# A change to a kernel

A Trainium2 kernel in Tile for eight cores. Each change is traced through the code before it is run; then its result is given, and at the end why.

## The inputs

From the reference program:

~~~python
kernel_name = 'mk_seq_postln_d1_jaxref_r4_c9b5e2'
~~~

The reference program's inputs, by name, type and shape, before any split over the cores:

~~~text
L0_attn_x: bfloat16 [8, 2048, 256]
L0_attn_Wq: bfloat16 [256, 256]
L0_attn_bq: bfloat16 [256]
L0_attn_Wk: bfloat16 [256, 256]
L0_attn_bk: bfloat16 [256]
L0_attn_Wv: bfloat16 [256, 256]
L0_attn_bv: bfloat16 [256]
L0_attn_Wo: bfloat16 [256, 256]
L0_attn_bo: bfloat16 [256]
L0_attn_rw: bfloat16 [16, 16, 64]
L0_ffn_Wg: bfloat16 [256, 1024]
L0_ffn_bg: bfloat16 [1024]
L0_ffn_Wu: bfloat16 [256, 1024]
L0_ffn_bu: bfloat16 [1024]
L0_ffn_Wd: bfloat16 [1024, 256]
L0_ffn_bd: bfloat16 [256]
L0_ffn_Wq: bfloat16 [256, 512]
L0_ffn_keys: bfloat16 [4, 64, 2, 64]
L0_ffn_down_embed: bfloat16 [1024, 256]
L0_ffn_up_embed: bfloat16 [1024, 256]
~~~

## The kernel

This version passes the check below.

~~~python
import concourse.bass as bass
import concourse.tile as tile
from concourse import mybir
from concourse.masks import make_identity
F32 = mybir.dt.float32
BF16 = mybir.dt.bfloat16
I32 = mybir.dt.int32
ALU = mybir.AluOpType
ACTF = mybir.ActivationFunctionType
AX = mybir.AxisListType
def input_shard_spec():
    return {"L0_attn_x": (("core_a", "core_b", "hbm"), None, None)}
def kernel(tc: tile.TileContext, ins: dict, outs: list) -> None:
    nc = tc.nc
    out = outs[0][:]
    x_in = ins["L0_attn_x"][:]
    A = lambda n: ins["L0_attn_" + n][:]
    Fi = lambda n: ins["L0_ffn_" + n][:]
    V, S, P, T = nc.vector, nc.scalar, nc.gpsimd, nc.tensor
    EPS = 1e-6
    LNEPS = 1e-5
    from contextlib import ExitStack
    with ExitStack() as st:
        pool = lambda name, bufs: st.enter_context(tc.sbuf_pool(name=name, bufs=bufs))
        psum = lambda name, bufs: st.enter_context(tc.psum_pool(name=name, bufs=bufs))
        cp = pool("const", 1)
        px = pool("px", 3)
        p2 = pool("p2", 2)
        pa_st = ExitStack()
        pa = pa_st.enter_context(tc.sbuf_pool(name="pa", bufs=1))
        pa3 = pa_st.enter_context(tc.sbuf_pool(name="pa3", bufs=3))
        ps_mm = psum("ps_mm", 4)
        ps_y = psum("ps_y", 1)
        ps_sm = psum("ps_sm", 2)
        ps_g = psum("ps_g", 1)
        MM = lambda: ps_mm.tile([128, 512], F32, name="mm", tag="mm")
        SM = lambda shape, dt, name: ps_sm.tile(shape, dt, name=name, tag="sm")
        Y2 = lambda: ps_y.tile([128, 512], F32, name="yy2", tag="yy2")
        warm = cp.tile([128, 1], F32, name="warm")
        P.memset(warm[:], 0.0)
        warm2 = cp.tile([128, 1], F32, name="warm2")
        S.activation(out=warm2[:], in_=warm[:], func=ACTF.Silu)
        wz = cp.tile([128, 128], BF16, name="wz")
        V.memset(wz[:], 0.0)
        wp_ = ps_y.tile([128, 512], F32, name="yy2", tag="yy2")
        for _ in range(22):
            T.matmul(wp_[:, 0:128], wz[:], wz[:], start=True, stop=True)
        x_sb = pa.tile([128, 4, 256], BF16, name="x_sb")
        xT = cp.tile([128, 2, 2048], BF16, name="xT")
        xv = x_in[0].rearrange("(t p) d -> p t d", p=128)
        wk = cp.tile([128, 2, 256], BF16, name="wk")
        wv = cp.tile([128, 2, 256], BF16, name="wv")
        wq = cp.tile([128, 2, 256], BF16, name="wq")
        wo = cp.tile([128, 2, 256], BF16, name="wo")
        rwl = pa.tile([128, 2, 64], BF16, name="rwl")
        brow = cp.tile([128, 2, 256], BF16, name="brow")
        bcol_in = pa.tile([32, 128], BF16, name="bcol_in")
        bk_in = pa.tile([2, 128], BF16, name="bk_in")
        wg = cp.tile([128, 2, 1024], BF16, name="wg")
        wu = cp.tile([128, 2, 1024], BF16, name="wu")
        de = cp.tile([128, 8, 256], BF16, name="de")
        ue = cp.tile([128, 8, 256], BF16, name="ue")
        wd = cp.tile([128, 8, 256], BF16, name="wd")
        wfq = pa.tile([128, 2, 4, 2, 64], BF16, name="wfq")
        keys = pa.tile([128, 2, 128], BF16, name="keys")
        ident = cp.tile([128, 128], BF16, name="ident")
        make_identity(nc, ident[:])
        bvb = pa.tile([128, 256], BF16, name="bvb")
        cen = cp.tile([128, 2, 256], BF16, name="cen")
        P.memset(cen[:], -1.0 / 256)
        for dc in range(2):
            V.tensor_tensor(out=cen[:, dc, dc * 128:dc * 128 + 128], in0=cen[:, dc, dc * 128:dc * 128 + 128],
                            in1=ident[:], op=ALU.add)
        V.memset(brow[:], 0.0)
        w2 = lambda a: a.rearrange("(c p) e -> p c e", p=128)
        vec = lambda a: a.rearrange("(c p) -> c p", p=128)
        ld = nc.sync.dma_start
        ld2 = nc.scalar.dma_start
        def xt_load(b):
            for dc in range(2):
                ld(out=xT[:, dc, b * 512:b * 512 + 512], in_=x_in[0, b * 512:b * 512 + 512, dc * 128:dc * 128 + 128],
                   transpose=True)
        ld(out=x_sb[:, 0:4, :], in_=xv[:, 0:4, :])
        ld2(out=wk[:], in_=w2(A("Wk")))
        ld(out=bk_in[:], in_=vec(A("bk")))
        ld2(out=bcol_in[16:18, :], in_=vec(A("bq")))
        ld(out=wv[:], in_=w2(A("Wv")))
        xt_load(1)
        ld2(out=rwl[:], in_=A("rw").rearrange("(c h) e f -> (h e) c f", c=2))
        ld2(out=bcol_in[0:8, :], in_=vec(Fi("bg")))
        ld2(out=bcol_in[8:16, :], in_=vec(Fi("bu")))
        xt_load(2)
        ld(out=wq[:], in_=w2(A("Wq")))
        xt_load(3)
        ld(out=bvb[:], in_=A("bv").partition_broadcast(128))
        ld(out=wo[:], in_=w2(A("Wo")))
        ld(out=brow[0:1, 0, :], in_=A("bo").unsqueeze(0))
        ld(out=brow[0:1, 1, :], in_=Fi("bd").unsqueeze(0))
        ld(out=keys[:], in_=w2(Fi("keys").rearrange("h k p n -> (h k) (p n)")))
        for dc in range(2):
            src = Fi("Wq")[dc * 128:(dc + 1) * 128, :].rearrange("d (p h n) -> d p h n", p=2, h=4)
            for pp in range(2):
                ld(out=wfq[:, dc, :, pp, :], in_=src[:, pp])
        ld(out=de[:], in_=w2(Fi("down_embed")))
        ld(out=wg[:], in_=w2(Fi("Wg")))
        ld(out=wu[:], in_=w2(Fi("Wu")))
        ld(out=wd[:], in_=w2(Fi("Wd")))
        ld(out=ue[:], in_=w2(Fi("up_embed")))
        hm_i = cp.tile([128, 8], I32, name="hm_i")
        P.iota(hm_i[:], [[-16, 8]], base=0, channel_multiplier=1)
        hm1 = cp.tile([128, 8], BF16, name="hm1")
        hm = cp.tile([128, 8], BF16, name="hm")
        V.tensor_scalar(out=hm1[:], in0=hm_i[:], scalar1=0.0, scalar2=None, op0=ALU.is_ge)
        V.scalar_tensor_tensor(out=hm[:], in0=hm_i[:], scalar=15.0, in1=hm1[:], op0=ALU.is_le, op1=ALU.mult)
        rwb = cp.tile([128, 2, 8, 64], BF16, name="rwb")
        rwf = rwb[:].rearrange("p c h f -> p c (h f)")
        ones0 = cp.tile([128, 128], BF16, name="ones0")
        P.memset(ones0[:], 0.0)
        P.memset(ones0[0:1, :], 1.0)
        epsc = cp.tile([128, 128], BF16, name="epsc")
        P.memset(epsc[:], EPS)
        kvm = cp.tile([128, 8, 34], BF16, name="kvm")
        P.memset(kvm[:], 0.0)
        P.memset(kvm[0:64, :, 0:16], 1.0)
        P.memset(kvm[0:64, :, 32:33], 1.0)
        P.memset(kvm[64:128, :, 16:32], 1.0)
        P.memset(kvm[64:128, :, 33:34], 1.0)
        kio = cp.tile([128, 512], I32, name="kio")
        P.iota(kio[:], [[0, 8], [1, 64]], base=0, channel_multiplier=0)
        iotaJ = cp.tile([128, 128, 2], BF16, name="iotaJ")
        P.iota(iotaJ[:], [[1, 128], [0, 2]], base=0, channel_multiplier=0, allow_small_or_imprecise_dtypes=True)
        mhalf = cp.tile([128, 4], F32, name="mhalf")
        P.memset(mhalf[:], -0.5)
        iota8 = cp.tile([128, 8, 32], BF16, name="iota8")
        P.iota(iota8[:], [[1, 8], [0, 32]], base=0, channel_multiplier=0, allow_small_or_imprecise_dtypes=True)
        tokm = cp.tile([128, 4, 32], BF16, name="tokm")
        P.memset(tokm[:], 0.0)
        for q in range(4):
            P.memset(tokm[32 * q:32 * q + 32, q, :], 1.0)
        BG = lambda c: bcol[:, c:c + 1]
        BU = lambda c: bcol[:, 8 + c:9 + c]
        BQ = lambda m: bcol[:, 16 + m:17 + m]
        BK = lambda m: bkcol[:, m:m + 1]
        vext = pa.tile([128, 16, 8, 34], BF16, name="vext")
        P.memset(vext[:, :, :, 32:34], 1.0)
        kvm2 = cp.tile([128, 8, 34], BF16, name="kvm2")
        P.memset(kvm2[:, :, 32:34], 0.0)
        epsn = cp.tile([128, 8, 2], BF16, name="epsn")
        P.memset(epsn[:], 1.0 / 128)
        fold = pa.tile([128, 8, 128], F32, name="fold")
        def centre(w, n):
            h = 128
            P.tensor_tensor(out=fold[:, 0:n, 0:h], in0=w[:, :, 0:h], in1=w[:, :, h:2 * h], op=ALU.add)
            while h > 1:
                h //= 2
                P.tensor_tensor(out=fold[:, 0:n, 0:h], in0=fold[:, 0:n, 0:h], in1=fold[:, 0:n, h:2 * h], op=ALU.add)
            mu = cp.tile([128, n, 1], F32, name="mu%d" % len(mus))
            P.tensor_scalar(out=mu[:], in0=fold[:, 0:n, 0:1], scalar1=-1.0 / 256, scalar2=None, op0=ALU.mult)
            mus.append(lambda c0=0, c1=n: P.tensor_tensor(
                out=w[:, c0:c1], in0=w[:, c0:c1], in1=mu[:, c0:c1].to_broadcast([128, c1 - c0, 256]), op=ALU.add))
        mus = []
        centre(wo, 2)
        mus[0]()
        centre(brow, 2)
        mus[1]()
        centre(wd, 8)
        centre(ue, 8)
        bcol = cp.tile([128, 18], F32, name="bcol")
        bkcol = cp.tile([128, 2], F32, name="bkcol")
        kvx = ps_g.tile([128, 8, 34], F32, name="kvx", tag="g")
        deT = cp.tile([128, 2, 1024], BF16, name="deT")
        keyT = cp.tile([128, 2, 128], BF16, name="keyT")
        wfqT = cp.tile([128, 4, 256], BF16, name="wfqT")
        wsim = cp.tile([128, 2, 512], BF16, name="wsim")
        kvb = cp.tile([128, 8, 34], BF16, name="kvb")
        dp = st.enter_context(tc.tile_pool(name="land", bufs=1, space=bass.MemoryType.DRAM))
        every = [dp.tile([8, 128, 1024], BF16, name="every0"), dp.tile([8, 128, 512], BF16, name="every1")]
        lastland = [cp.tile([128, 8, 256], BF16, name="ll%d" % t) for t in range(4)]
        ET = mybir.EngineType
        qTs, qps = {}, {}
        def q_chunks(b, PS=None, dve=()):
            bs = slice(b * 512, b * 512 + 512)
            def qT_piece(m):
                if m == 0:
                    qTs[b] = p2.tile([128, 2, 512], BF16, name="qT")
                    qps[b] = p2.tile([128, 8, 512], BF16, name="qp")
                pp = (PS or MM)()
                for dc in range(2):
                    T.matmul(pp[:], wq[:, dc, m * 128:m * 128 + 128], xT[:, dc, bs], start=dc == 0, stop=dc == 1)
                S.activation(out=qTs[b][:, m, :], in_=pp[:], func=ACTF.Identity, bias=BQ(m), scale=1.0)
            def qp_piece(pr):
                m, r = pr // 4, pr % 4
                pp = (PS or MM)()
                T.matmul(pp[:], rwf[:, m, r * 128:r * 128 + 128], qTs[b][:, m, :], start=True, stop=True)
                if pr in dve:
                    V.tensor_scalar(out=qps[b][:, pr, :], in0=pp[:], scalar1=0.0, scalar2=None, op0=ALU.max)
                else:
                    S.activation(out=qps[b][:, pr, :], in_=pp[:], func=ACTF.Relu)
            return [lambda m=m: qT_piece(m) for m in range(2)] + [lambda p=p: qp_piece(p) for p in range(8)]
        def x_transpose(b):
            bs = slice(b * 512, b * 512 + 512)
            tp = SM([128, 2, 512], BF16, "tp")
            for t in range(4):
                for dc in range(2):
                    T.transpose(tp[:, dc, t * 128:t * 128 + 128], x_sb[:, 4 * b + t, dc * 128:dc * 128 + 128], ident[:])
            if b == 0:
                for dc in range(2):
                    V.tensor_copy(out=xT[:, dc, bs], in_=tp[:, dc])
            else:
                S.copy(out=xT[:, :, bs], in_=tp[:])
        kTs = {}
        def k_proj(b, m):
            bs = slice(b * 512, b * 512 + 512)
            if m == 0:
                kTs[b] = pa.tile([128, 2, 512], BF16, name="kT%d" % (b % 2))
            pp = MM()
            for dc in range(2):
                T.matmul(pp[:], wk[:, dc, m * 128:m * 128 + 128], xT[:, dc, bs], start=dc == 0, stop=dc == 1)
            S.activation(out=kTs[b][:, m, :], in_=pp[:], func=ACTF.Identity, bias=BK(m), scale=1.0)
        def v_pair(tt0):
            vp = Y2()
            for u in range(2):
                for dc in range(2):
                    T.matmul(vp[:, u * 256:u * 256 + 256], xT[:, dc, (tt0 + u) * 128:(tt0 + u) * 128 + 128], wv[:, dc, :],
                             start=dc == 0, stop=dc == 1)
            S.activation(out=vext[:, tt0:tt0 + 2, :, 0:32].rearrange("p t a b -> p (t a) b"),
                         in_=vp[:].rearrange("p (a b) -> p a b", b=32), func=ACTF.Copy)
        kpts = {}
        def k_feat(tt):
            b, t = tt // 4, tt % 4
            kpts[tt] = pa3.tile([128, 2, 4, 128], BF16, name="kpt")
            for m in range(2):
                pp = MM()
                T.matmul(pp[:], kTs[b][:, m, t * 128:t * 128 + 128], rwf[:, m, :], start=True, stop=True)
                V.tensor_scalar(out=kpts[tt][:, m].rearrange("p r f -> p (r f)"), in0=pp[:], scalar1=0.0, scalar2=EPS,
                                op0=ALU.max, op1=ALU.add)
        def kv_acc(tt):
            for pr in range(8):
                T.matmul(kvx[:, pr, :], kpts[tt][:, pr // 4, pr % 4, :], vext[:, tt, pr, :],
                         start=(tt == 0 and pr == 0), stop=tt == 15, skip_group_check=True)
        def wsim_part(dc, pp):
            wp = MM()
            for h in range(4):
                T.matmul(wp[:, h * 64:h * 64 + 64], wfqT[pp * 64:pp * 64 + 64, h, dc * 128:dc * 128 + 128],
                         keyT[pp * 64:pp * 64 + 64, h // 2, (h % 2) * 64:(h % 2) * 64 + 64], start=True, stop=True)
            (V.tensor_copy if dc else S.copy)(out=wsim[:, dc, pp * 256:pp * 256 + 256], in_=wp[:, 0:256])
        def deT_part(dc, half):
            tp = ps_mm.tile([128, 4, 128], BF16, name="tp2", tag="mm")
            for c in range(4):
                T.transpose(tp[:, c, :], de[:, half * 4 + c, dc * 128:dc * 128 + 128], ident[:])
            V.tensor_copy(out=deT[:, dc, half * 512:half * 512 + 512], in_=tp[:].rearrange("p a b -> p (a b)"))
        with tc.manual_schedule(engines={ET.PE, ET.Activation, ET.DVE}):
            x_transpose(0)
            bct = SM([128, 32], BF16, "bct")
            T.transpose(bct[:, 0:2], bk_in[:], ident[0:2, 0:2])
            V.tensor_copy(out=bkcol[:], in_=bct[:, 0:2])
            k_proj(0, 0)
            k_proj(0, 1)
            for c in range(2):
                V.tensor_tensor(out=rwb[:, c], in0=rwl[:, c].unsqueeze(1).to_broadcast([128, 8, 64]),
                                in1=hm[:].unsqueeze(2).to_broadcast([128, 8, 64]), op=ALU.mult)
            q0 = q_chunks(0, lambda: SM([128, 512], F32, "qps"))
            for tt in range(16):
                b = tt // 4
                if tt % 2 == 0:
                    v_pair(tt)
                if b < 3:
                    if tt % 4 == 2:
                        k_proj(b + 1, 0)
                    elif tt % 4 == 3:
                        k_proj(b + 1, 1)
                    elif tt == 4:
                        bct = SM([128, 32], BF16, "bct")
                        T.transpose(bct[:, 0:18], bcol_in[0:18, :], ident[0:18, 0:18])
                        V.tensor_copy(out=bcol[:], in_=bct[:, 0:18])
                        q0.pop(0)()
                    elif tt == 8:
                        q0.pop(0)()
                else:
                    q0.pop(0)()
                k_feat(tt)
                if b == 3:
                    q0.pop(0)()
                if tt >= 2:
                    kv_acc(tt - 2)
            V.tensor_tensor(out=kvm2[:, :, 0:32], in0=bvb[:].rearrange("p (a b) -> p a b", b=32), in1=kvm[:, :, 0:32],
                            op=ALU.mult)
            kv_acc(14)
            tp = SM([128, 2, 128], BF16, "tp3")
            for c in range(2):
                T.transpose(tp[:, c, :], keys[:, c, :], ident[:])
            S.copy(out=keyT[:], in_=tp[:])
            kv_acc(15)
            t1 = pa.tile([128, 8, 34], F32, name="t1")
            V.tensor_tensor(out=t1[:], in0=kvm2[:], in1=kvx[:, :, 32:33].to_broadcast([128, 8, 34]), op=ALU.mult)
            kvf = pa.tile([128, 8, 34], F32, name="kvf")
            V.tensor_tensor(out=kvf[:], in0=kvx[:], in1=kvm[:], op=ALU.mult)
            V.tensor_tensor(out=kvb[:], in0=kvf[:], in1=t1[:], op=ALU.add)
            tp = SM([128, 4, 256], BF16, "tp4")
            for h in range(4):
                for dc in range(2):
                    T.transpose(tp[:, h, dc * 128:dc * 128 + 128], wfq[:, dc, h].rearrange("d p n -> d (p n)"), ident[:])
            S.copy(out=wfqT[:], in_=tp[:])
        pa_st.close()
        p3 = st.enter_context(tc.sbuf_pool(name="p3", bufs=3, reuse_waits="tile"))
        p4 = st.enter_context(tc.sbuf_pool(name="p4", bufs=4, reuse_waits="tile"))
        p5 = st.enter_context(tc.sbuf_pool(name="p5", bufs=2, reuse_waits="tile"))
        def ln_stats(yp):
            sq = p3.tile([128, 256], BF16, name="sq")
            ss = p3.tile([128, 1], F32, name="ss")
            S.activation(out=sq[:], in_=yp, func=ACTF.Square, accum_out=ss[:])
            rs = p3.tile([128, 1], F32, name="rs")
            P.tensor_scalar(out=rs[:], in0=ss[:], scalar1=1.0 / 256, scalar2=LNEPS, op0=ALU.mult, op1=ALU.add)
            P.tensor_tensor(out=rs[:], in0=rs[:], in1=mhalf[:, 0:1], op=ALU.pow)
            return rs[:]
        def ln_pair(b, ts):
            B = blk[b]
            mv = p3.tile([128, 2, 2], F32, name="mvp")
            for i, t in enumerate(ts):
                bst = p3.tile([128, 6], F32, name="bst")
                V.bn_stats(out=bst[:], in_=B.yp[t])
                V.bn_aggr(out=mv[:, i, :], in_=bst[:])
            rs = p3.tile([128, 2], F32, name="rsp")
            P.tensor_scalar(out=rs[:], in0=mv[:, :, 1], scalar1=LNEPS, scalar2=None, op0=ALU.add)
            P.tensor_tensor(out=rs[:], in0=rs[:], in1=mhalf[:, 0:2], op=ALU.pow)
            for i, t in enumerate(ts):
                B.ln[t] = rs[:, i:i + 1]
        class Blk:
            pass
        blk = [Blk() for _ in range(4)]
        def A1p(b, t):
            B = blk[b]
            if t == 0:
                B.ob = p2.tile([128, 4, 256], BF16, name="obf")
                B.oT = p2.tile([128, 2, 512], BF16, name="oT")
                B.x1 = p2.tile([128, 4, 256], BF16, name="x1")
                B.x1T = px.tile([128, 2, 512], BF16, name="x1T")
                B.tv = p2.tile([128, 2, 16, 8], F32, name="tv")
                B.yp, B.ln, B.at, B.sp = {}, {}, {}, {}
            qp = qps[b]
            if b == 0 and t >= 2:
                at = ps_mm.tile([128, 8, 34], F32, name="atm", tag="mm")
            else:
                at = SM([128, 8, 34], F32, "at")
            T.matmul(at[:], epsc[:], kvb[:], start=True, stop=False, skip_group_check=True)
            T.matmul(at[:, :, 32:34], epsc[:], epsn[:], start=False, stop=False, skip_group_check=True)
            for pr in range(8):
                T.matmul(at[:, pr, :], qp[:, pr, t * 128:t * 128 + 128], kvb[:, pr, :], start=False, stop=pr == 7,
                         skip_group_check=True)
            B.at[t] = at
        def A1v(b, t):
            B = blk[b]
            at = B.at[t]
            rn = p3.tile([128, 8, 2], F32, name="rn")
            V.reciprocal(out=rn[:], in_=at[:, :, 32:34])
            V.tensor_tensor(out=B.ob[:, t, :].rearrange("p (a h d) -> p a h d", a=8, h=2),
                            in0=at[:, :, 0:32].rearrange("p a (h d) -> p a h d", h=2),
                            in1=rn[:].unsqueeze(3).to_broadcast([128, 8, 2, 16]), op=ALU.mult)
        def A2(b, t):
            B = blk[b]
            tp = SM([128, 2, 128], BF16, "tpo")
            for dc in range(2):
                T.transpose(tp[:, dc, :], B.ob[:, t, dc * 128:dc * 128 + 128], ident[:])
            S.copy(out=B.oT[:, :, t * 128:t * 128 + 128], in_=tp[:])
        def A3p(b, t):
            B = blk[b]
            gs = slice(b * 512 + t * 128, b * 512 + t * 128 + 128)
            GB = lambda: ps_g.tile([128, 512], F32, name="gb", tag="g")
            YS = lambda: SM([128, 512], F32, "ys")
            yp = (MM if b else (Y2, GB, YS, YS)[t])()[:, 0:256]
            T.matmul(yp, ones0[:], brow[:, 0, :], start=True, stop=False)
            for dc in range(2):
                T.matmul(yp, xT[:, dc, gs], cen[:, dc, :], start=False, stop=False)
            for dc in range(2):
                T.matmul(yp, B.oT[:, dc, t * 128:t * 128 + 128], wo[:, dc, :], start=False, stop=dc == 1)
            B.yp[t] = yp
        def A3v(b, t):
            blk[b].ln[t] = ln_stats(blk[b].yp[t])
        def A3b(b, t):
            B = blk[b]
            rs = B.ln[t]
            S.activation(out=B.x1[:, t, :], in_=B.yp[t], func=ACTF.Copy, scale=rs)
        def A4(b, t):
            B = blk[b]
            if b == 0:
                tp = ps_mm.tile([128, 2, 128], BF16, name="tpm", tag="mm")
            else:
                tp = SM([128, 2, 128], BF16, "tpo")
            for dc in range(2):
                T.transpose(tp[:, dc, :], B.x1[:, t, dc * 128:dc * 128 + 128], ident[:])
            (V.tensor_copy if b == 1 else S.copy)(out=B.x1T[:, :, t * 128:t * 128 + 128], in_=tp[:])
        def A5p(b, t):
            B = blk[b]
            sp = SM([128, 512], F32, "sim")
            for dc in range(2):
                T.matmul(sp[:], B.x1T[:, dc, t * 128:t * 128 + 128], wsim[:, dc, :], start=dc == 0, stop=dc == 1)
            B.sp[t] = sp
        def A5v(b, t):
            B = blk[b]
            sp = B.sp[t]
            pk = p5.tile([128, 512], I32, name="pk")
            V.scalar_tensor_tensor(out=pk[:], in0=sp[:].bitcast(I32), scalar=-64, in1=kio[:],
                                   op0=ALU.bitwise_and, op1=ALU.bitwise_or)
            pkf = pk[:].bitcast(F32)
            for pp in range(2):
                for h in range(4):
                    V.max(out=B.tv[:, pp, t * 4 + h, :], in_=pkf[:, (pp * 4 + h) * 64:(pp * 4 + h) * 64 + 64])
        def A1(b, t):
            A1p(b, t)
            A1v(b, t)
        def A3(b, t):
            A3p(b, t)
            A3v(b, t)
        def A5(b, t):
            A5p(b, t)
            A5v(b, t)
        SEGS = [(0, 1, 8, 0), (1, 2, 4, 8), (2, 4, 2, 12), (4, 8, 1, 16)]
        def K1(b):
            B = blk[b]
            tv = B.tv
            ti = p2.tile([128, 2, 16, 8], I32, name="ti")
            V.tensor_scalar(out=ti[:], in0=tv[:].bitcast(I32), scalar1=63, scalar2=None, op0=ALU.bitwise_and)
            tx = p2.tile([128, 16, 8], I32, name="tx")
            V.tensor_scalar(out=tx[:], in0=ti[:, 0], scalar1=64, scalar2=1023, op0=ALU.mult, op1=ALU.min)
            B.cv = p2.tile([128, 16, 20], F32, name="cv")
            B.cj = p2.tile([128, 16, 20], I32, name="cj")
            for (a0, a1, nb, off) in SEGS:
                na = a1 - a0
                shp = [128, 16, na, nb]
                P.tensor_tensor(out=B.cv[:, :, off:off + na * nb].rearrange("p g (a b) -> p g a b", a=na),
                                in0=tv[:, 0, :, a0:a1].unsqueeze(3).to_broadcast(shp),
                                in1=tv[:, 1, :, 0:nb].unsqueeze(2).to_broadcast(shp), op=ALU.add)
                V.tensor_tensor(out=B.cj[:, :, off:off + na * nb].rearrange("p g (a b) -> p g a b", a=na),
                                in0=tx[:, :, a0:a1].unsqueeze(3).to_broadcast(shp),
                                in1=ti[:, 1, :, 0:nb].unsqueeze(2).to_broadcast(shp), op=ALU.bitwise_or)
        def K2(b):
            B = blk[b]
            cpk = p2.tile([128, 16, 20], I32, name="cpk")
            V.scalar_tensor_tensor(out=cpk[:], in0=B.cv[:].bitcast(I32), scalar=-1024, in1=B.cj[:],
                                   op0=ALU.bitwise_and, op1=ALU.bitwise_or)
            B.sel = p2.tile([128, 16, 8], F32, name="sel")
            for g in range(16):
                V.max(out=B.sel[:, g, :], in_=cpk[:, g, :].bitcast(F32))
            B.df = p2.tile([128, 16, 8], F32, name="df")
            V.tensor_tensor(out=B.df[:], in0=B.sel[:], in1=B.sel[:, :, 0:1].to_broadcast([128, 16, 8]), op=ALU.subtract)
        def K3(b):
            B = blk[b]
            si = B.sel[:].rearrange("p a b -> p (a b)").bitcast(I32)
            li = p2.tile([128, 128], I32, name="li")
            V.tensor_scalar(out=li[:], in0=si, scalar1=127, scalar2=None, op0=ALU.bitwise_and)
            hi = p2.tile([128, 128], I32, name="hi")
            V.tensor_scalar(out=hi[:], in0=si, scalar1=7, scalar2=7, op0=ALU.logical_shift_right, op1=ALU.bitwise_and)
            lb = p2.tile([128, 128], BF16, name="lb")
            P.tensor_copy(out=lb[:], in_=li[:])
            hb = p2.tile([128, 128], BF16, name="hb")
            P.tensor_copy(out=hb[:], in_=hi[:])
            B.lb, B.hb = lb, hb
        def K4(b):
            B = blk[b]
            lb, hb = B.lb, B.hb
            B.lT = p2.tile([128, 4, 32], BF16, name="lT")
            hT = p2.tile([128, 4, 32], BF16, name="hT")
            V.transpose(B.lT[:].rearrange("p a b -> p (a b)"), lb[:])
            V.transpose(hT[:].rearrange("p a b -> p (a b)"), hb[:])
            sm = p2.tile([128, 16], F32, name="smx")
            V.tensor_reduce(out=sm[:], in_=B.ex[:], axis=AX.X, op=ALU.add)
            rc = p2.tile([128, 16], F32, name="rc")
            V.reciprocal(out=rc[:], in_=sm[:])
            pb = p2.tile([128, 16, 8], BF16, name="pb")
            V.tensor_tensor(out=pb[:], in0=B.ex[:], in1=rc[:].unsqueeze(2).to_broadcast([128, 16, 8]), op=ALU.mult)
            pT = p2.tile([128, 4, 32], BF16, name="pT")
            V.transpose(pT[:].rearrange("p a b -> p (a b)"), pb[:].rearrange("p a b -> p (a b)"))
            B.X = p2.tile([128, 4, 8, 32], BF16, name="X")
            V.tensor_tensor(out=B.X[:], in0=hT[:].unsqueeze(2).to_broadcast([128, 4, 8, 32]),
                            in1=iota8[:].unsqueeze(1).to_broadcast([128, 4, 8, 32]), op=ALU.is_equal)
            B.pm = p2.tile([128, 4, 4, 32], BF16, name="pm")
            (P if b else V).tensor_tensor(out=B.pm[:], in0=pT[:].unsqueeze(2).to_broadcast([128, 4, 4, 32]),
                            in1=tokm[:].unsqueeze(1).to_broadcast([128, 4, 4, 32]), op=ALU.mult)
            B.Y, B.XP = {}, {}
        def onehot(b, s):
            B = blk[b]
            t, hh = s // 2, s % 2
            free = {5: "wg", 6: "wu", 7: "deT"}
            if b == 3 and s in free:
                Y = cp.tile([128, 8, 128, 2], BF16, name=free[s])
            else:
                Y = p4.tile([128, 8, 128, 2], BF16, name="Y")
            lv = B.lT[:, t, hh * 16:hh * 16 + 16].rearrange("p (a b) -> p a b", b=2).unsqueeze(2)
            V.tensor_tensor(out=Y[:], in0=lv.to_broadcast([128, 8, 128, 2]),
                            in1=iotaJ[:].unsqueeze(1).to_broadcast([128, 8, 128, 2]), op=ALU.is_equal)
            B.Y[s] = Y
        def xprod(b, s):
            B = blk[b]
            t, hh = s // 2, s % 2
            if hh == 0:
                B.XP[t] = p3.tile([128, 8, 4, 32], BF16, name="XP")
            cs = slice(4 * hh, 4 * hh + 4)
            (V if hh and (b, t) != (3, 2) else P).tensor_tensor(out=B.XP[t][:, cs], in0=B.X[:, t, cs].unsqueeze(2).to_broadcast([128, 4, 4, 32]),
                            in1=B.pm[:, t].unsqueeze(1).to_broadcast([128, 4, 4, 32]), op=ALU.mult)
        def guz_gu(b, c):
            B = blk[b]
            if c == 0:
                B.hid = p2.tile([128, 8, 512], BF16, name="hid")
                B.Sz = p2.tile([128, 8, 512], BF16, name="Sz")
                B.ot = p2.tile([128, 4, 256], BF16, name="ot")
                B.y2, B.ln2, B.Pt, B.G = {}, {}, {}, {}
            cs_ = slice(c * 128, c * 128 + 128)
            x1T = B.x1T
            gp = MM()
            for dc in range(2):
                T.matmul(gp[:], wg[:, dc, cs_], x1T[:, dc, :], start=dc == 0, stop=dc == 1)
            sg = p3.tile([128, 512], BF16, name="sg")
            S.activation(out=sg[:], in_=gp[:], func=ACTF.Silu, bias=BG(c), scale=1.0)
            up = MM()
            for dc in range(2):
                T.matmul(up[:], wu[:, dc, cs_], x1T[:, dc, :], start=dc == 0, stop=dc == 1)
            us = p3.tile([128, 512], BF16, name="us")
            S.activation(out=us[:], in_=up[:], func=ACTF.Identity, bias=BU(c), scale=1.0)
            P.tensor_tensor(out=B.hid[:, c, :], in0=us[:], in1=sg[:], op=ALU.mult)
        def guz_z(b, c):
            B = blk[b]
            zp = MM()
            for dc in range(2):
                T.matmul(zp[:], deT[:, dc, c * 128:c * 128 + 128], B.x1T[:, dc, :], start=dc == 0, stop=dc == 1)
            S.activation(out=B.Sz[:, c, :], in_=zp[:], func=ACTF.Silu)
        def Gp(b, s):
            B = blk[b]
            t, hh = s // 2, s % 2
            if hh == 0:
                B.Pt[t] = p2.tile([128, 8, 4, 2, 16], BF16, name="Pt")
            if b < 3 or s == 0:
                G = ps_g.tile([128, 8, 4, 16], F32, name="G", tag="g")
            else:
                G = ps_mm.tile([128, 8, 4, 16], F32, name="G", tag="mm")
            for i in range(16):
                T.matmul(G[:, :, :, i], B.Y[s][:, i // 2, :, i % 2], B.XP[t][:, :, :, hh * 16 + i], start=True, stop=True)
            B.G[s] = G
            if b >= 2 or s < 4:
                B.G[s] = p5.tile([128, 8, 4, 16], BF16, name="gs")
                S.copy(out=B.G[s][:], in_=G[:])
        def Gv(b, s):
            B = blk[b]
            t, hh = s // 2, s % 2
            Szv = B.Sz[:].rearrange("p c (t q h s) -> p c t q h s", t=4, q=4, h=2)
            V.tensor_tensor(out=B.Pt[t][:, :, :, hh, :], in0=B.G[s][:], in1=Szv[:, :, t, :, hh, :], op=ALU.mult)
        def y2_mlp(b, t, c0=0, c1=8):
            B = blk[b]
            ts = slice(t * 128, t * 128 + 128)
            if c0 == 0:
                if b == 0:
                    if t % 2 == 0:
                        B.yb = Y2()
                    yp = B.yb[:, (t % 2) * 256:(t % 2) * 256 + 256]
                elif (b, t) in ((2, 3), (3, 1), (3, 2)):
                    yp = SM([128, 512], F32, "ys")[:, 0:256]
                else:
                    yp = Y2()[:, 0:256]
                B.y2[t] = yp
                T.matmul(yp, ones0[:], brow[:, 1, :], start=b > 0 or t % 2 == 0, stop=False, skip_group_check=b == 0)
                for dc in range(2):
                    T.matmul(yp[:, dc * 128:dc * 128 + 128], B.x1T[:, dc, ts], ident[:], start=False, stop=False,
                             skip_group_check=b == 0)
            for c in range(c0, c1):
                T.matmul(B.y2[t], B.hid[:, c, ts], wd[:, c, :], start=False, stop=False, skip_group_check=b == 0)
        def y2_exp(b, t):
            B = blk[b]
            yp = B.y2[t]
            for c in range(8):
                T.matmul(yp, B.Pt[t][:, c].rearrange("p q h s -> p (q h s)"), ue[:, c, :], start=False, stop=c == 7,
                         skip_group_check=b == 0)
        def y2_v(b, t):
            blk[b].ln2[t] = ln_stats(blk[b].y2[t])
        def ln2_apply(b, t):
            B = blk[b]
            rs = B.ln2[t]
            S.activation(out=B.ot[:, t, :], in_=B.y2[t], func=ACTF.Copy, scale=rs)
        grp = [list(range(8))]
        cch = []
        outr = out.rearrange("r (t p) d -> r p t d", p=128)
        outp = out.rearrange("r (t p) d -> p r t d", p=128)
        lands = []
        def send(cc, i, land, b, t0, t1):
            ot = blk[b].ot[:, t0:t1, :].rearrange("p t d -> p (t d)")
            T0, T1 = 4 * b + t0, 4 * b + t1
            in_dram = any(land is e for e in every)
            if in_dram:
                land = land[:]
            inc = cc.remote_dma_broadcast_einops(land, ot, remote_sem=cc.sems[i],
                                                 repeat="R p f -> S R p f" if in_dram else "R p f -> S p R f")
            cc.wait_inc(cc.sems[i], inc, acquire=[land])
            for i, t in enumerate(range(T0, T1)):
                if in_dram:
                    ld(out=outr[:, :, t, :], in_=land[:, :, i * 256:i * 256 + 256])
                else:
                    ld(out=outp[:, :, t, :], in_=land[:, :, i * 256:i * 256 + 256])
        def send_first():
            with tc.collective(replica_groups=grp, shared_outs=[every[0][:]], sems=1) as cc:
                send(cc, 0, every[0], 0, 0, 4)
        def open_sends():
            lands.extend([cp.tile([128, 8, 512], BF16, name="xT"), p2.tile([128, 8, 512], BF16, name="qp"),
                          p2.tile([128, 2, 8, 256], BF16, name="qp")])
            cm = tc.collective(replica_groups=grp, shared_outs=[e[:] for e in every[1:] + lands + lastland], sems=9)
            cch.append((cm, cm.__enter__()))
        def send_tile(t):
            send(cch[0][1], 4 + t, lastland[t][:], 3, t, t + 1)
        def expk(b):
            B = blk[b]
            B.ex = p2.tile([128, 16, 8], F32, name="ex")
            S.activation(out=B.ex[:], in_=B.df[:], func=ACTF.Exp)
        with tc.manual_schedule(engines={ET.PE, ET.Activation, ET.DVE, ET.Pool}):
            q1 = q_chunks(1, dve=range(8))
            nq = lambda: q1.pop(0)()
            for t in range(4):
                A1p(0, t)
            A1v(0, 0)
            A1v(0, 1)
            A2(0, 0)
            A1v(0, 2)
            A2(0, 1)
            A3p(0, 0)
            A1v(0, 3)
            A2(0, 2)
            A3p(0, 1)
            A2(0, 3)
            nq()
            A3p(0, 2)
            A3p(0, 3)
            ln_pair(0, (0, 1))
            ln_pair(0, (2, 3))
            A3b(0, 0)
            A3b(0, 1)
            nq()
            for i in range(2):
                wsim_part(0, i)
            A4(0, 0)
            A4(0, 1)
            nq()
            deT_part(0, 0)
            A3b(0, 2)
            A3b(0, 3)
            nq()
            for i in range(2):
                wsim_part(1, i)
            A4(0, 2)
            A4(0, 3)
            nq()
            deT_part(1, 0)
            nq()
            mus[2]()
            for p in range(-1, 3):
                qn = q_chunks(p + 3, dve=(2, 3, 5, 7) if p < 0 else ()) if p + 3 < 4 else []
                a = p + 2 if p < 2 else None
                for k in range(8):
                    t, hh = k // 2, k % 2
                    def qpop():
                        for _ in range(2 if k >= 6 else 1):
                            if qn:
                                qn.pop(0)()
                    def kst():
                        if k == 3:
                            K1(p + 1)
                        elif k == 4:
                            K2(p + 1)
                            K3(p + 1)
                        elif k == 6:
                            K4(p + 1)
                    inA = lambda i: a is not None and 0 <= i < 4
                    if p < 0 and 1 <= k < 3:
                        mus[3](4 * k - 4, 4 * k)
                    if p == 1 and k == 7:
                        open_sends()
                    if p >= 0:
                        Gp(p, k)
                    if k < 4:
                        A5p(p + 1, k)
                    if p < 0 and k == 0:
                        guz_gu(0, 0)
                        for _ in range(2):
                            nq()
                        guz_z(0, 0)
                        for _ in range(2):
                            nq()
                    if inA(k):
                        A1p(a, k)
                    if p < 0 and 1 <= k < 3:
                        deT_part(k - 1, 1)
                    if inA(k - 3):
                        A3v(a, k - 3)
                    if hh == 0:
                        if t > 0 and p >= 0:
                            y2_v(p, t - 1)
                        elif t == 0 and p > 0:
                            y2_v(p - 1, 3)
                    if inA(k - 4):
                        A4(a, k - 4)
                    if p >= 0 or k > 0:
                        guz_gu(p + 1, k)
                    if k == 5:
                        expk(p + 1)
                    if p < 0 and k in (5, 6):
                        y2_mlp(0, k - 5, 0, 5)
                    if inA(k - 1):
                        A2(a, k - 1)
                    if inA(k - 3):
                        A3b(a, k - 3)
                    if p >= 0 and hh == 1:
                        y2_mlp(p, t, 5 if p == 0 and t < 2 else 0)
                    if p >= 0 or k > 0:
                        guz_z(p + 1, k)
                    if p < 0 and k >= 4:
                        kst()
                    qpop()
                    if p >= 0 and k == 0:
                        Gv(p, k)
                    if inA(k):
                        A1v(a, k)
                    if p >= 0 and k > 0:
                        Gv(p, k)
                    if k < 4:
                        A5v(p + 1, k)
                    if inA(k - 2):
                        A3p(a, k - 2)
                    if p >= 0 and hh == 1:
                        y2_exp(p, t)
                    if p >= 0 or k < 4:
                        kst()
                    nb, ns = (p, k + 2) if k < 6 else (p + 1, k - 6)
                    if nb >= 0:
                        if hh == 0:
                            xprod(nb, ns)
                        if hh == 0 and (k < 6 or p < 0):
                            xprod(nb, ns + 1)
                        elif k == 7 and p >= 0:
                            xprod(nb, ns)
                        if k != 4:
                            if k == 5 and p >= 0:
                                onehot(nb, ns - 1)
                            onehot(nb, ns)
                    if hh == 0:
                        if t > 0 and p >= 0:
                            ln2_apply(p, t - 1)
                        elif t == 0 and p > 0:
                            ln2_apply(p - 1, 3)
                    elif k == 1 and p == 1:
                        send_first()
                    elif k == 1 and p == 2:
                        send(cch[0][1], 0, lands[0][:], 1, 0, 2)
                        send(cch[0][1], 1, every[1], 1, 2, 4)
                    elif k == 5 and p == 2:
                        send(cch[0][1], 2, lands[1][:], 2, 0, 2)
                    elif k == 7 and p == 2:
                        send(cch[0][1], 3, lands[2][:, 0], 2, 2, 3)
            def one(s):
                if s < 8:
                    onehot(3, s)
            def two(t):
                xprod(3, 2 * t)
                xprod(3, 2 * t + 1)
            xprod(3, 2)
            Gp(3, 0)
            Gp(3, 1)
            y2_v(2, 3)
            one(2)
            xprod(3, 3)
            Gv(3, 0)
            y2_mlp(3, 0)
            Gp(3, 2)
            Gv(3, 1)
            one(3)
            two(2)
            ln2_apply(2, 3)
            send(cch[0][1], 8, lands[2][:, 1], 2, 3, 4)
            one(4)
            Gv(3, 2)
            y2_mlp(3, 1)
            y2_exp(3, 0)
            Gp(3, 3)
            one(5)
            Gv(3, 3)
            Gp(3, 4)
            y2_v(3, 0)
            xprod(3, 6)
            y2_mlp(3, 2)
            one(6)
            Gv(3, 4)
            ln2_apply(3, 0)
            send_tile(0)
            y2_exp(3, 1)
            Gp(3, 5)
            one(7)
            xprod(3, 7)
            Gv(3, 5)
            y2_v(3, 1)
            ln2_apply(3, 1)
            send_tile(1)
            y2_mlp(3, 3)
            Gp(3, 6)
            Gv(3, 6)
            Gp(3, 7)
            Gv(3, 7)
            y2_exp(3, 2)
            y2_v(3, 2)
            ln2_apply(3, 2)
            send_tile(2)
            y2_exp(3, 3)
            y2_v(3, 3)
            ln2_apply(3, 3)
            send_tile(3)
            cch[0][0].__exit__(None, None, None)
~~~

## The check

Each version is built for the chip and then run in the instruction-level simulator with its race detector on. The run must end, and the outputs must be finite and agree with the reference within bounds. A version can fail by a data race, a semaphore race, a deadlock, NaN or inf, wrong values, a read of memory that it has not written, or a refusal by the build. The simulator fills memory that was never written with NaN and refuses most reads of bytes that still belong to an earlier tile. Tile gives a tile its slot at its first write; tiles of one tag take their slots in the order in which the code first writes them, while other ready work may be reordered; a deadlock over slots is found when the kernel is built.

## Change 1, to the kernel above

~~~diff
--- before.py
+++ after.py
@@ -53,7 +53,7 @@
         wq = cp.tile([128, 2, 256], BF16, name="wq")
         wo = cp.tile([128, 2, 256], BF16, name="wo")
         rwl = pa.tile([128, 2, 64], BF16, name="rwl")
-        brow = cp.tile([128, 2, 256], BF16, name="brow")
+        brow = cp.tile([128, 1, 256], BF16, name="brow")
         bcol_in = pa.tile([32, 128], BF16, name="bcol_in")
         bk_in = pa.tile([2, 128], BF16, name="bk_in")
         wg = cp.tile([128, 2, 1024], BF16, name="wg")
@@ -87,6 +87,7 @@
         ld(out=wv[:], in_=w2(A("Wv")))
         xt_load(1)
         ld2(out=rwl[:], in_=A("rw").rearrange("(c h) e f -> (h e) c f", c=2))
+        ld2(out=bcol_in[18:20, :], in_=vec(A("bo")))
         ld2(out=bcol_in[0:8, :], in_=vec(Fi("bg")))
         ld2(out=bcol_in[8:16, :], in_=vec(Fi("bu")))
         xt_load(2)
@@ -94,8 +95,7 @@
         xt_load(3)
         ld(out=bvb[:], in_=A("bv").partition_broadcast(128))
         ld(out=wo[:], in_=w2(A("Wo")))
-        ld(out=brow[0:1, 0, :], in_=A("bo").unsqueeze(0))
-        ld(out=brow[0:1, 1, :], in_=Fi("bd").unsqueeze(0))
+        ld(out=brow[0:1, 0, :], in_=Fi("bd").unsqueeze(0))
         ld(out=keys[:], in_=w2(Fi("keys").rearrange("h k p n -> (h k) (p n)")))
         for dc in range(2):
             src = Fi("Wq")[dc * 128:(dc + 1) * 128, :].rearrange("d (p h n) -> d p h n", p=2, h=4)
@@ -161,11 +161,11 @@
         mus = []
         centre(wo, 2)
         mus[0]()
-        centre(brow, 2)
+        centre(brow, 1)
         mus[1]()
         centre(wd, 8)
         centre(ue, 8)
-        bcol = cp.tile([128, 18], F32, name="bcol")
+        bcol = cp.tile([128, 20], F32, name="bcol")
         bkcol = cp.tile([128, 2], F32, name="bkcol")
         kvx = ps_g.tile([128, 8, 34], F32, name="kvx", tag="g")
         deT = cp.tile([128, 2, 1024], BF16, name="deT")
@@ -178,6 +178,10 @@
         lastland = [cp.tile([128, 8, 256], BF16, name="ll%d" % t) for t in range(4)]
         ET = mybir.EngineType
         qTs, qps = {}, {}
+        def add_bo(b):
+            for dc in range(2):
+                V.tensor_scalar(out=xT[:, dc, b * 512:b * 512 + 512], in0=xT[:, dc, b * 512:b * 512 + 512],
+                                scalar1=bcol[:, 18 + dc:19 + dc], scalar2=None, op0=ALU.add)
         def q_chunks(b, PS=None, dve=()):
             bs = slice(b * 512, b * 512 + 512)
             def qT_piece(m):
@@ -188,6 +192,8 @@
                 for dc in range(2):
                     T.matmul(pp[:], wq[:, dc, m * 128:m * 128 + 128], xT[:, dc, bs], start=dc == 0, stop=dc == 1)
                 S.activation(out=qTs[b][:, m, :], in_=pp[:], func=ACTF.Identity, bias=BQ(m), scale=1.0)
+                if m == 1 and b > 0:
+                    add_bo(b)
             def qp_piece(pr):
                 m, r = pr // 4, pr % 4
                 pp = (PS or MM)()
@@ -271,8 +277,8 @@
                         k_proj(b + 1, 1)
                     elif tt == 4:
                         bct = SM([128, 32], BF16, "bct")
-                        T.transpose(bct[:, 0:18], bcol_in[0:18, :], ident[0:18, 0:18])
-                        V.tensor_copy(out=bcol[:], in_=bct[:, 0:18])
+                        T.transpose(bct[:, 0:20], bcol_in[0:20, :], ident[0:20, 0:20])
+                        V.tensor_copy(out=bcol[:], in_=bct[:, 0:20])
                         q0.pop(0)()
                     elif tt == 8:
                         q0.pop(0)()
@@ -285,6 +291,7 @@
                     kv_acc(tt - 2)
             V.tensor_tensor(out=kvm2[:, :, 0:32], in0=bvb[:].rearrange("p (a b) -> p a b", b=32), in1=kvm[:, :, 0:32],
                             op=ALU.mult)
+            add_bo(0)
             kv_acc(14)
             tp = SM([128, 2, 128], BF16, "tp3")
             for c in range(2):
@@ -368,9 +375,8 @@
             GB = lambda: ps_g.tile([128, 512], F32, name="gb", tag="g")
             YS = lambda: SM([128, 512], F32, "ys")
             yp = (MM if b else (Y2, GB, YS, YS)[t])()[:, 0:256]
-            T.matmul(yp, ones0[:], brow[:, 0, :], start=True, stop=False)
-            for dc in range(2):
-                T.matmul(yp, xT[:, dc, gs], cen[:, dc, :], start=False, stop=False)
+            for dc in range(2):
+                T.matmul(yp, xT[:, dc, gs], cen[:, dc, :], start=dc == 0, stop=False)
             for dc in range(2):
                 T.matmul(yp, B.oT[:, dc, t * 128:t * 128 + 128], wo[:, dc, :], start=False, stop=dc == 1)
             B.yp[t] = yp
@@ -556,18 +562,24 @@
                 else:
                     yp = Y2()[:, 0:256]
                 B.y2[t] = yp
-                T.matmul(yp, ones0[:], brow[:, 1, :], start=b > 0 or t % 2 == 0, stop=False, skip_group_check=b == 0)
+                row = b == 0 and t < 2
+                if row:
+                    T.matmul(yp, ones0[:], brow[:, 0, :], start=t == 0, stop=False, skip_group_check=True)
                 for dc in range(2):
-                    T.matmul(yp[:, dc * 128:dc * 128 + 128], B.x1T[:, dc, ts], ident[:], start=False, stop=False,
-                             skip_group_check=b == 0)
+                    T.matmul(yp[:, dc * 128:dc * 128 + 128], B.x1T[:, dc, ts], ident[:],
+                             start=dc == 0 and not row and (b > 0 or t % 2 == 0), stop=False, skip_group_check=True)
             for c in range(c0, c1):
-                T.matmul(B.y2[t], B.hid[:, c, ts], wd[:, c, :], start=False, stop=False, skip_group_check=b == 0)
+                T.matmul(B.y2[t], B.hid[:, c, ts], wd[:, c, :], start=False, stop=False, skip_group_check=True)
+        def add_bd(b):
+            for dc in range(2):
+                x1T = blk[b].x1T
+                V.tensor_scalar(out=x1T[:, dc, :], in0=x1T[:, dc, :], scalar1=bdcol[:, dc:dc + 1], scalar2=None, op0=ALU.add)
         def y2_exp(b, t):
             B = blk[b]
             yp = B.y2[t]
             for c in range(8):
                 T.matmul(yp, B.Pt[t][:, c].rearrange("p q h s -> p (q h s)"), ue[:, c, :], start=False, stop=c == 7,
-                         skip_group_check=b == 0)
+                         skip_group_check=True)
         def y2_v(b, t):
             blk[b].ln2[t] = ln_stats(blk[b].y2[t])
         def ln2_apply(b, t):
@@ -647,6 +659,11 @@
             deT_part(1, 0)
             nq()
             mus[2]()
+            bct = SM([128, 2], BF16, "bct")
+            for dc in range(2):
+                T.transpose(bct[:, dc:dc + 1], brow[0:1, 0, dc * 128:dc * 128 + 128], ident[0:1, 0:1])
+            bdcol = cp.tile([128, 2], F32, name="bdcol")
+            V.tensor_copy(out=bdcol[:], in_=bct[:])
             for p in range(-1, 3):
                 qn = q_chunks(p + 3, dve=(2, 3, 5, 7) if p < 0 else ()) if p + 3 < 4 else []
                 a = p + 2 if p < 2 else None
@@ -664,6 +681,8 @@
                             K3(p + 1)
                         elif k == 6:
                             K4(p + 1)
+                    if k == 0 and p >= 0:
+                        add_bd(p)
                     inA = lambda i: a is not None and 0 <= i < 4
                     if p < 0 and 1 <= k < 3:
                         mus[3](4 * k - 4, 4 * k)
@@ -763,6 +782,7 @@
             one(2)
             xprod(3, 3)
             Gv(3, 0)
+            add_bd(3)
             y2_mlp(3, 0)
             Gp(3, 2)
             Gv(3, 1)
~~~

### Trace

1. Hunks in order.
- `brow` shrinks to `[128, 1, 256]` and holds only bd.
- bo is loaded into `bcol_in[18:20, :]`; bd is loaded into `brow[0:1, 0, :]`.
- `centre(brow, 1)`; `bcol` becomes 20 columns.
- `add_bo(b)` adds columns 18 and 19 into `xT` in place on VectorE. It is called after `qT_piece(1)` for b>0, and after the tt loop for b=0.
- The bcol transpose is widened to 20.
- `A3p` drops its brow matmul; its start moves to the first cen matmul.
- `y2_mlp` keeps the row only for b=0, t<2; otherwise start moves to the first x1T matmul.
- `add_bd(b)` adds `bdcol` into x1T in place; `skip_group_check` is now True throughout.
- A new `bct` of `[128, 2]` BF16, tag "sm", is filled by two one-column transposes and copied to `bdcol`.
- `add_bd` is called at k=0 for p=0..2, and as `add_bd(3)` in the tail.

2. Are the `bcol_in` rows complete before the 20-row transpose? Rows 0:8 (bg), 8:16 (bu), 16:18 (bq) and 18:20 (bo, 256 = 2x128) are all loaded. The output `bct[:, 0:20]` has an even count from column 0, so every 2-byte pair is an aligned word. BG, BU and BQ keep their indices.

3. Does `add_bo` alter `xT` before a reader that needs plain x?
- Block 0: q0 pops `qT_piece(0)` at tt=4 and `qT_piece(1)` at tt=8. All k_proj and v_pair calls lie before or inside the tt loop, and `add_bo(0)` follows it.
- Block 1: `add_bo(1)` comes with the second `nq()`, in the second section, after every K and V projection.
- Blocks 2 and 3: qn at p=-1 and p=0 pops `qT_piece(1)` at k=1. `A3p(2, ..)` starts at p=0, k=2, and `A3p(3, ..)` at p=1.
- bcol is written at tt=4, before all of these.
Tile orders the in-place write after PE reads of the same tile, so this closes on program order.

4. Is the A3p sum still right? cen holds I - 1/256, so cen applied to x+bo gives centred x plus centred bo, which is what the removed row supplied. `start=dc == 0` covers all 256 columns of yp. The rounding of x+bo to bf16 is of the size that x1 already takes. No fault here.

5. Does `add_bd` corrupt a reader of plain x1T? Readers are A5p, guz_gu, guz_z and y2_mlp.
- Block 0: guz_gu and guz_z run at p=-1, k=0..7; A5p at k=0..3. `add_bd(0)` comes at p=0, k=0. `y2_mlp(0, 0, 0, 5)` and `(0, 1, 0, 5)` run at p=-1, k=5 and 6, before the addition, and use `row`. Their later calls with c0=5 skip the bias part. Tiles t=2 and 3 run after it without the row.
- Block 1: sim and guz run at p=0; `add_bd(1)` at p=1, k=0.
- Block 3: guz finishes at p=2, k=7; `add_bd(3)` stands before `y2_mlp(3, 0)`.
Each tile receives bd exactly once in intent.

6. Written-bits in y2_mlp.
- For b>0, the dc=0 matmul with start writes columns 0:128 and clears the bank's bits. The dc=1 matmul without start meets clear bits at 128:256 and overwrites. The wd matmuls then add over set bits.
- For b=0, t=2, start clears the bank. t=3 at columns 256:512 never starts and finds clear bits.
- For t=0 and t=1 the row matmul does the same as before.
No stale sum arises.

7. Space and names. brow loses 512 bytes a partition; bcol gains 8 and bdcol is 8. `bdcol` is assigned in the enclosing kernel before any call of add_bd. The "sm" slot is released by the immediate tensor_copy; the two YS tiles were read by `A3b(0, 2)` and `A3b(0, 3)` earlier. Neither a space fault nor a slot cycle appears.

8. The bdcol transposes. The lines are `T.transpose(bct[:, dc:dc + 1], brow[0:1, 0, dc * 128:dc * 128 + 128], ident[0:1, 0:1])` for dc=0 and 1, with bct in BF16. The input is `[1, 128]` and the output `[128, 1]`: one 2-byte element per partition. brow was centred by `mus[1]()` long before, so the source is defined.

Are one-element outputs safe? The Trainium skill's PSUM page says that a PE transpose of 2-byte elements writes two slots at a time as one 4-byte word. The first slot takes the half its address names, and a last slot without a partner is paired with zero.
- dc=0: byte offset 0 in word 0. The low half gets bd[0:128], the high half gets 0.
- dc=1: byte offset 2, in the same word 0. The high half gets bd[128:256], and the low half gets 0.
The second transpose therefore wipes column 0.

The passing transposes differ: `bct[:, 0:2]` and `bct[:, 0:18]` begin at column 0 with even counts, and the others are 128 wide.

9. Consequence. After `V.tensor_copy(out=bdcol[:], in_=bct[:])`, `bdcol[:, 0]` is 0 and `bdcol[:, 1]` is right. `add_bd` then adds nothing to features 0..127. Block 0 tiles 2 and 3 and all of blocks 1 to 3 lose half of bd, and the remaining half has a nonzero mean in general. The LayerNorm's mean of squares then sees the wrong vector. Values stay finite. The size of the error depends on the drawn bd, which is not printed.

10. Could this be refused instead? Column 1 starts at 2 bytes, a multiple of its element size, and a transpose may write its input dtype to PSUM. The Trainium skill does not say that a build rejects an odd transpose width, so refusal is possible but not shown.

11. Remaining places. The in-place DVE additions read and write identical addresses, so no partial overlap arises. Their SBUF operands all start at partition 0. The collective lines are untouched.

12. Weighing. Ordering, written-bits and space all close. The one certain departure is the pair of one-column bf16 transposes sharing a word, met on every schedule. The forecast is wrong values from a lost half of bd. The doubts are a refusal at build, or a bias too small (or a simulator too simple) for the loss to show.

Verdict before the run: it gives wrong values (chance of passing: 33 in 100).

### Result

The version deadlocked.

~~~text
concourse.bass_interp.DeadlockException: Deadlock detected!
Tile tpo_1022 (needed by I-1023, InstMatmult from kernel.py::370) is waiting for a slot of tag 'sm' of pool 'ps_sm' (bufs=2); all of that tag's slots are held by at_994, sim_991.
If the tiles on a line above must be live at the same time, raise bufs= for their tag or give some of them another tag.
Core 0, ins I-1024, InstMatmult from kernel.py::370 deadlocked waiting for instruction I-1023, InstMatmult from kernel.py::370 to start in instruction I-1024
Core 0, ins I-1025, InstTensorCopy from kernel.py::371 deadlocked waiting for instruction I-1024, InstMatmult from kernel.py::370 to complete in instruction I-1025
Core 0, ins I-1025, InstTensorCopy from kernel.py::371 deadlocked waiting for instruction I-1023, InstMatmult from kernel.py::370 to complete in instruction I-1025
Core 0, ins I-1027, InstMatmult from kernel.py::530 deadlocked waiting for instruction I-1024, InstMatmult from kernel.py::370 to start in instruction I-1027
Core 0, ins I-1028, InstMatmult from kernel.py::530 deadlocked waiting for instruction I-1027, InstMatmult from kernel.py::530 to start in instruction I-1028
Core 0, ins I-1029, InstActivation from kernel.py::531 deadlocked waiting for instruction I-1028, InstMatmult from kernel.py::530 to complete in instruction I-1029
Core 0, ins I-1029, InstActivation from kernel.py::531 deadlocked waiting for instruction I-1025, InstTensorCopy from kernel.py::371 to start in instruction I-1029
Core 0, ins I-1031, InstMatmult from kernel.py::193 deadlocked waiting for instruction I-1028, InstMatmult from kernel.py::530 to start in instruction I-1031
Core 0, ins I-1031, InstMatmult from kernel.py::193 deadlocked waiting for instruction I-1027, InstMatmult from kernel.py::530 to start in instruction I-1031
Core 0, ins I-1032, InstMatmult from kernel.py::193 deadlocked waiting for instruction I-1027, InstMatmu
~~~

## Trying a fix

I-1023, the first transpose of `A2(1, 0)` at p=-1, k=1, needs an "sm" slot. Both are held: `sim_991` by `A5p(0, 1)`, `at_994` by `A1p(1, 1)`. They are freed by `A5v(0, 1)` and `A1v(1, 1)` on VectorE. The change queued `add_bo(2)` ahead of both, inside `qpop()`. It overwrites `xT` after the PE matmul of `qT_piece(1)` (line 193, I-1031), queued behind `guz_z` (line 530) and I-1023: a cycle. The printed message is cut before naming VectorE, so that link is recounted. `add_bo(3)` has the same order at p=0. A repair must put both behind `A5v`, still before `A3p`. Separately, step 8's shared-word transposes need fp32 columns, supplied by two identity matmuls.

~~~diff
--- before.py
+++ after.py
@@ -193,5 +193,5 @@
                     T.matmul(pp[:], wq[:, dc, m * 128:m * 128 + 128], xT[:, dc, bs], start=dc == 0, stop=dc == 1)
                 S.activation(out=qTs[b][:, m, :], in_=pp[:], func=ACTF.Identity, bias=BQ(m), scale=1.0)
-                if m == 1 and b > 0:
+                if m == 1 and b == 1:
                     add_bo(b)
             def qp_piece(pr):
@@ -660,7 +660,7 @@
             nq()
             mus[2]()
-            bct = SM([128, 2], BF16, "bct")
-            for dc in range(2):
-                T.transpose(bct[:, dc:dc + 1], brow[0:1, 0, dc * 128:dc * 128 + 128], ident[0:1, 0:1])
+            bct = SM([128, 2], F32, "bct")
+            for dc in range(2):
+                T.matmul(bct[:, dc:dc + 1], brow[0:1, 0, dc * 128:dc * 128 + 128], ident[0:1, 0:1], start=True, stop=True)
             bdcol = cp.tile([128, 2], F32, name="bdcol")
             V.tensor_copy(out=bdcol[:], in_=bct[:])
@@ -738,4 +738,6 @@
                     if k < 4:
                         A5v(p + 1, k)
+                    if k == 1 and qn:
+                        add_bo(p + 3)
                     if inA(k - 2):
                         A3p(a, k - 2)
~~~

`A1v` and `A5v` no longer stand behind a PE reader that follows `A2`, so both slots can be freed. `add_bo(2)` and `add_bo(3)` still precede their `A3p` by nearly a whole p. At k=1 `qn` holds eight pieces for p=-1 and 0, and none later. The fp32 matmuls copy bd exactly and leave each other's column alone. The remaining risks are the unreached parts, chiefly the in-place bias additions and the rounding they add. Chance of passing: 83 in 100.

The patched version passed the check.

The pass confirms that the slot cycle is gone for blocks 2 and 3. It does not test the matmul hunks alone, and the patched version was not run on a chip. The patch cures the fault and keeps the change; it gives up only the early place of two `add_bo` calls. "need fp32 columns" is too strong: bf16 transposes into two separate 4-byte words would also do. "A repair must put both behind `A5v`" is too strict as well: `A1v` already frees `at_994`, and one slot is enough for I-1023. "Nearly a whole p" is slightly short: `add_bo(2)` stands at p=-1, k=1 and `A3p(2, 0)` at p=0, k=2, which is nine steps of k, and block 3 has the same distance.

## Why change 1 failed

The message gives the slot request and the waits behind it on TensorE; the VectorE link comes from the code, and the passing patch bears it out. Under `tc.manual_schedule` each listed engine keeps written order. So, while every slot of a tag is held, a VectorE write may not stand before all the reads that would free one if it waits for TensorE work behind a request for such a slot. Before the change, the `qpop()` at k=1 gave VectorE nothing, so `A1v` could run.

On a chip. The build stops while the instructions are being ordered, so no program exists and nothing reaches a chip.

The trace in hindsight. Step 7 went wrong: "Neither a space fault nor a slot cycle appears." It looked only at the slot of the new `bct`. Step 3 closed `add_bo` on data order, "Tile orders the in-place write after PE reads", and did not ask what stands behind that wait on VectorE. The line `ps_sm = psum("ps_sm", 2)` and the body of k=1 were there to be read together. Step 12's claim that ordering closes falls with this, and so does its "one certain departure". The verdict of wrong values was therefore wrong too: a deadlock was not even among its doubts.

The account of the two one-column transposes in steps 8 and 9 agrees with the Trainium skill's rule that 2-byte transpose elements are written as whole 4-byte words. No run showed its effect: the build stopped first, and the patched version has matmuls in their place.

To carry over. When an instruction that waits for another engine, such as an in-place VectorE write, is added under a manual schedule, list which pool slots are held at that point and which later instructions of its own engine free them. Then check that the work it must wait for does not stand behind a request for a slot that only those later instructions can free.
